# A change to a kernel

A Trainium2 kernel in raw Bass. Each change is traced through the code before it is run; then its result is given, and at the end why.

## The inputs

From the reference program:

~~~python
kernel_name = 'mk_macaron_d2_jaxref_r4_19f759'
~~~

The reference program's inputs, by name, type and shape:

~~~text
L0_attn_hidden_states: float32 [2, 2048, 256]
L0_attn_Wq: float32 [256, 256]
L0_attn_bq: float32 [256]
L0_attn_Wk: float32 [256, 256]
L0_attn_bk: float32 [256]
L0_attn_Wv: float32 [256, 256]
L0_attn_bv: float32 [256]
L0_attn_W1: float32 [256, 256]
L0_attn_b1: float32 [256]
L0_attn_W2: float32 [256, 16]
L0_attn_b2: float32 [16]
L0_ffn_wg: float32 [256, 8]
L0_ffn_W: float32 [8, 256, 256]
L0_ffn_b: float32 [8, 256]
L1_attn_W_in: float32 [256, 256]
L1_attn_b_in: float32 [256]
L1_attn_W_out: float32 [256, 256]
L1_attn_b_out: float32 [256]
L1_attn_decay: float32 []
L1_attn_mix: float32 []
L1_ffn_Wg: float32 [256, 8]
L1_ffn_bg: float32 [8]
L1_ffn_W1: float32 [8, 256, 256]
L1_ffn_b1: float32 [8, 256]
L1_ffn_W2: float32 [8, 256, 256]
L1_ffn_b2: float32 [8, 256]
~~~

## The kernel

This version passes the check below. Parts that the changes do not touch are left out, as marked.

~~~python
from contextlib import ExitStack
import numpy as np
import concourse.bass as bass
from concourse import mybir
ALU = mybir.AluOpType
ACT = mybir.ActivationFunctionType
AX_X = mybir.AxisListType.X
F32 = mybir.dt.float32
BF16 = mybir.dt.bfloat16
I32 = mybir.dt.int32
P = 128
B, S = 2, 2048
D = 256
KD = D // P
T = B * S
NT = T // P
TB = S // P
E = 8
# ... lines 19 to 24 stand in the diff
LN_EPS = 1e-5
STD_EPS = 1e-6
NORM_MIN = 1e-4
PHASES = ("moe0", "attn", "moe0", "moe1", "mixer", "moe1")
# ... lines 29 to 34 stand in the diff
    def __init__(self, eng, sem):
        self.eng, self.sem, self.n, self.seen = eng, sem, 0, {}
    def wait(self, *ticks):
        for tick in ticks:
            if tick is None:
                continue
            if isinstance(tick, list):
                self.wait(*tick)
                continue
            sem, value = tick
            if self.seen.get(sem.name, 0) < value:
                self.eng.wait_ge(sem, value)
                self.seen[sem.name] = value
    def done(self, instruction):
        instruction.then_inc(self.sem, 1)
        self.n += 1
        return (self.sem, self.n)
    def last(self):
        return (self.sem, self.n) if self.n else None
class Transfers:
    def __init__(self, queue, sems):
        self.queue, self.sems, self.count, self.i = queue, sems, [0] * len(sems), 0
    def start(self, issue):
        k = self.i % len(self.sems)
        self.i += 1
        self.queue.wait((self.sems[k], self.count[k]) if self.count[k] else None)
        issue().then_inc(self.sems[k], 16)
        self.count[k] += 16
        return (self.sems[k], self.count[k])
    def all(self):
        return [(s, c) for s, c in zip(self.sems, self.count) if c]
# ... lines 66 to 68 left out
def build(nc, ctx, a, out):
    def sb(name, shape, dt=F32):
        return ctx.enter_context(nc.sbuf_tensor(name, shape, dt))
# ... lines 72 to 77 left out
    sp = Queue(nc.sync, sem("sp_done"))
    loads = Transfers(sp, [sem(f"load{i}") for i in range(12)])
    stores = Transfers(sp, [sem(f"store{i}") for i in range(8)])
    scatters = Transfers(pool, [sem(f"scatter{i}") for i in range(8)])
    gathers = Transfers(pool, [sem(f"gather{i}") for i in range(8)])
    def load(dst, src, *after):
        sp.wait(*after)
        return loads.start(lambda: nc.sync.dma_start(dst, src))
# ... lines 86 to 116 stand in the diff
    ONESF = sb("ones_f", [P, P])
    HALF = sb("half_col", [P, 1])
# ... lines 119 to 135 stand in the diff
    def take_bank(choice=range(6)):
        choice = list(choice)
        b = choice[turn[0] % len(choice)]
        turn[0] += 1
        pe.wait(bank_free[b])
# ... lines 141 to 161 stand in the diff
                                                  allow_small_or_imprecise_dtypes=True)
    io(REV[:, :], [[-1, E]], E, 0)
# ... lines 164 to 199 stand in the diff
                bn_free[t % 8] = done = dve.done(nc.vector.bn_aggr(MV[:, t, :], STATS[:, t % 8, :]))
            act.wait(done, consts)
            lo, hi = g[0], g[-1] + 1
            root = act.done(nc.scalar.activation(SD[:, lo:hi], MV[:, lo:hi, 1], ACT.Sqrt, bias=EPS[:, 0:1]))
            return lo, hi, root
        pending = statistics(groups[0])
        for i, g in enumerate(groups):
            lo, hi, root = pending
            if i + 1 < len(groups):
                pending = statistics(groups[i + 1])
            dve.wait(root)
            dve.wait(dve.done(nc.vector.reciprocal(RSTD[:, lo:hi], SD[:, lo:hi])))
            for t in g:
                yield t, dve.done(nc.vector.tensor_scalar(dest(t), X[:, t, :], MV[:, t, 0:1], RSTD[:, t:t + 1],
                                                          ALU.subtract, ALU.mult))
# ... lines 215 to 234 stand in the diff
            pair = t // 2
            b = take_bank()
            pe.wait(tick)
# ... lines 238 to 241 left out
            turned = pe.done(ins)
            act.wait(turned, st["xtr_free"][pair % 3])
            evacuated[pair] = bank_free[b] = act.done(nc.scalar.activation(
# ... lines 245 to 370 stand in the diff
        def expert_pair(j):
            e = (2 * j) // (CAP // P)
            b = take_bank()
            pe.wait(xst_ready[j], weights)
# ... lines 375 to 377 left out
                                           start=(k == 0), stop=(k == KD - 1))
            xst_free[j % ring] = pe.done(ins)
            dve.wait(pe.last(), ys_free[j % ring], weights, st["arena_free"])
# ... lines 381 to 389 stand in the diff
            if j + 2 < n_pairs:
                fetch(j + 2)
# ... lines 392 to 402 stand in the diff
            at[0] += n
            assert at[0] <= ARENA_N
            return carve(at[0] - n, n, parts)
        ring = 3
# ... lines 407 to 413 stand in the diff
        YS = part(ring * 2 * D).rearrange("p (r i d) -> p r i d", r=ring, i=2)
        w_of = lambda name, k: a[name][:, k * P:(k + 1) * P, :].rearrange("e p f -> p e f")
        weights = [load(W[:, k, :].rearrange("p (e f) -> p e f", e=E), w_of(name, k), st["arena_free"])
                   for W, name in ((W1, "w1"), (W2, "w2")) for k in range(KD)]
        BR = carve(L1 + 2 * KD * E * D + E * D, E * D, 1)
        PART = carve(L1 + 2 * KD * E * D + 2 * E * D, E * D // 2, 1).bitcast(BF16)
        for n, name in enumerate(("b1", "b2")):
            got = load(BR, a[name], st["arena_free"], dve.last() if n else None)
            dve.wait(got, st["arena_free"])
            for i in range(3):
                dve.wait(dve.done(nc.vector.tensor_copy(PART, BR)))
                placed = load(B3[n][i:i + 1, :], PART, dve.last())
                if i < 2:
                    dve.wait(dve.done(nc.vector.tensor_tensor(BR, BR, PART, ALU.subtract)))
# ... lines 428 to 453 stand in the diff
            act.wait(*after)
            return act.done(nc.scalar.activation(o, i, ACT.Copy))
        def copy_dve(o, i, *after):
            dve.wait(*after)
            return dve.done(nc.vector.tensor_copy(o, i))
        def layer(j, SRC, W, bias, src):
            r = j % ring
            b = take_bank()
# ... lines 462 to 468 stand in the diff
                    nc.tensor.matmul(psum[b][:, i * D:(i + 1) * D], SRC[:, r, i, k, :], W[:, k, where],
                                     start=(k == 0), stop=False)
# ... lines 471 to 474 left out
        def first(j):
            b = layer(j, XST, W1, B3[0], "xst")
            act.wait(pe.last(), free["hs"][j % ring])
            ready["hs"][j] = bank_free[b] = act.done(nc.scalar.activation(
                HS[:, j % ring, :, :].rearrange("p i d -> p (i d)"), psum[b][:, :], ACT.Gelu))
        def second(j):
            b = layer(j, HT, W2, B3[1], "ht")
# ... lines 482 to 489 stand in the diff
            if 0 <= j - 1 < n_pairs:
                turn_pair(j - 1, "xs", "xst", XS, XST, copy_act)
            if 0 <= j - 2 < n_pairs:
                first(j - 2)
# ... lines 494 to 503 stand in the diff
        dve.wait(st["xn_free"])
        def dest(t):
            pair = (t - batch * TB) // 2
            dve.wait(st["xtr_free"][pair % 3])
            return LNR[:, pair % 3, t % 2, :]
        for t, tick in layernorm(list(range(batch * TB, (batch + 1) * TB)), dest):
            if t % 2 == 0:
                continue
            pair = (t - batch * TB) // 2
            b = take_bank()
            pe.wait(tick, consts)
# ... lines 515 to 519 left out
            act.wait(pe.last())
            bank_free[b] = act.done(nc.scalar.activation(
                XT[:, :, 2 * pair * P:2 * (pair + 1) * P], psum[b][:, :].rearrange("p (k c) -> p k c", k=KD), ACT.Copy))
            ticks[2 * pair] = ticks[2 * pair + 1] = bank_free[b]
# ... lines 524 to 529 stand in the diff
        at = [0]
        def part(n, parts=P):
            at[0] += n
            assert at[0] <= ARENA_N, at[0]
            return carve(at[0] - n, n, parts)
        VOP_F = part(TB * H * VP // 2)
        VOP = VOP_F.bitcast(BF16).rearrange("p (t h c) -> p t h c", t=TB, h=H)
# ... lines 537 to 541 left out
        HM = VOP_F[:, 0:2 * H * D].rearrange("p (s h l d) -> p s h l d", s=2, h=H, l=S // P)
# ... lines 543 to 564 left out
        free = st["arena_free"]
# ... lines 566 to 572 left out
        for q in (pe, dve, act):
            q.wait(wt, free)
        pool.wait(free)
# ... lines 576 to 583 left out
        def prepare(batch):
# ... lines 585 to 588 left out
            dve.wait(dve.done(nc.vector.tensor_reduce(MEANS, XT[:, :, :], AX_X, ALU.add)))
# ... lines 590 to 615 left out
            def turn_rows(i):
                s, c = steps[i]
                pe.wait(by_head[s])
                for half in range(2):
                    b = take_bank()
                    for j in range(2):
                        row = HM[:, s, 4 * c + 2 * half + j, :, :].rearrange("p l d -> p (l d)")
# ... lines 623 to 640 left out
            def score(i):
# ... lines 642 to 703 left out
            for g in range(TB // 4):
# ... lines 705 to 738 left out
                rows = lambda n: VOP[:, tt, :, n * VC:(n + 1) * VC].rearrange("p t h c -> p (t h) c")
                u = U[:, r, :, :, :].rearrange("p t h c -> p (t h) c")
                act.wait(whole, vop_free)
                hi = act.done(nc.scalar.activation(rows(0), u, ACT.Copy))
# ... lines 743 to 747 left out
                lo = dve.done(nc.vector.tensor_tensor(rows(2), u, rows(1), ALU.subtract))
# ... lines 749 to 757 left out
            dve.wait(pe.done(ins), cb_zero, act.last())
            bank_free[b] = dve.done(nc.vector.tensor_copy(CB[0:2 * DH, :], psum[b][0:2 * DH, 0:H]))
            return dict(q_stored=q_stored, z_read=z_read, nkt=nkt, parts=parts_done, cb=bank_free[b])
        def spread_q(hh, info):
            last = [sign_made[k] for k in sign_made if hh - 2 >= 0 and k // TB == hh - 2]
            act_dve = last + (info["z_read"] if hh % H < 2 else [])
            qb_ready[hh] = load(QB[:, hh % 2, :], zq_rows[hh, :].partition_broadcast(P), info["q_stored"], act_dve)
        def sign_tile(hh, kt, info):
            g = hh * TB + kt
            h = hh % H
            after = [qb_ready[hh], pe_tile.get(g - RING)]
            if kt in ACT_KT:
                act.wait(after, info["nkt"], info["parts"])
                sign_made[g] = act.done(nc.scalar.activation(SG[:, g % RING, :], QB[:, hh % 2, :], ACT.Sign,
                                                             bias=NKT[:, kt, h:h + 1]))
            else:
                dve.wait(after, info["nkt"], info["parts"])
                sign_made[g] = dve.done(nc.vector.tensor_scalar(SG[:, g % RING, :], QB[:, hh % 2, :], KTM[:, kt, h:h + 1],
                                                                0.5, ALU.is_gt, ALU.subtract))
        def accumulate(hh, kt, chunks, info):
            g = hh * TB + kt
            pe.wait(sign_made[g], info["parts"])
            for c in chunks:
                b = bank_of(hh, c)
                if kt == 0:
                    pe.wait(bank_free[b])
# ... lines 784 to 793 left out
        turned, summed = {}, {}
        def turn_back(hh, c):
            b = 6 + c % 2
            pe.wait(evac[hh, c], bank_free[b])
# ... lines 798 to 803 left out
        def sum_parts(hh, c):
            b = 6 + c % 2
            dve.wait(turned[hh, c], a_free[hh % 2])
# ... lines 807 to 810 left out
        def norm_first(hh):
# ... lines 812 to 814 left out
            pool.wait(pool.done(nc.gpsimd.tensor_tensor(N1[:, r, :], A[:, r, :, 2 * DH], q, ALU.mult)))
            norm[hh] = pool.done(nc.gpsimd.tensor_tensor(N2[:, r, :], N1[:, r, :], A[:, r, :, 2 * DH + 1], ALU.subtract))
            pool.wait(pool.done(nc.gpsimd.tensor_tensor(CT, A[:, r, :, 0:DH], q.unsqueeze(2).broadcast_to([P, TB, DH]),
                                                        ALU.mult)))
            pool.wait(pool.done(nc.gpsimd.tensor_tensor(CT, CT, A[:, r, :, DH:2 * DH], ALU.subtract)))
# ... lines 820 to 824 left out
        def add_context(hh):
            r, batch, h = hh % 2, hh // H, hh % H
            pool.wait(norm[hh])
            pool.wait(pool.done(nc.gpsimd.tensor_tensor(CT, CT, N1[:, r, :].unsqueeze(2).broadcast_to([P, TB, DH]), ALU.mult)))
# ... lines 829 to 841 left out
        for batch in range(B):
# ... lines 843 to 864 left out
            for t in range(batch * TB, (batch + 1) * TB):
                x_ready[t] = pool.last()
# ... lines 867 to 872 stand in the diff
        def part(n, parts=P):
            at[0] += n
            assert at[0] <= ARENA_N, at[0]
            return carve(at[0] - n, n, parts)
# ... lines 877 to 885 left out
        free = st["arena_free"]
# ... lines 887 to 892 left out
        for q in (pe, dve, act):
            q.wait(wt, free)
        dve.wait(dve.done(nc.vector.tensor_scalar(SCAL[:, 2:3], SCAL[:, 1:2], -1.0, 1.0, ALU.mult, ALU.add)))
        dve.wait(dve.done(nc.vector.memset(SHIFT[:, :, 0:1], 0.0)))
        tmp_free = [None] * 4
        for batch in range(B):
            xt = transposed(batch, XT, dve.last())
            dve.wait(xt, pe.last())
            dve.wait(dve.done(nc.vector.tensor_scalar(SHIFT[:, :, 1:S + 1], XT[:, :, :], SCAL[:, 2:3], None, ALU.mult)))
# ... lines 902 to 907 left out
            for m in range(KD):
                for c in range(S // BANK):
# ... lines 910 to 913 left out
                    act.wait(pe.done(ins), dve.last() if batch else None)
                    bank_free[b] = act.done(nc.scalar.activation(HT[:, m, c * BANK:(c + 1) * BANK], psum[b][:, :], ACT.Relu,
                                                                 bias=BIN[:, m:m + 1]))
                dve.wait(bank_free[b])
# ... lines 918 to 920 left out
            for pair in range(TB // 2):
# ... lines 922 to 933 left out
                pool.wait(bank_free[b])
                tmp_free[r] = pool.done(nc.gpsimd.tensor_tensor(X[:, t:t + 2, :], X[:, t:t + 2, :], TMPO[:, r, :, :], ALU.add))
                x_ready[t] = x_ready[t + 1] = tmp_free[r]
        st["xn_free"] = [pe.last(), dve.last()]
# ... lines 938 to 943 stand in the diff
    sp.wait(stores.all(), loads.all())
def kernel(**inputs):
# ... lines 946 to 948 left out
    column = lambda v: np.ascontiguousarray(v.reshape(KD, P).T)
# ... lines 950 to 970 left out
~~~

## The check

Each version is built for the chip and then run in the instruction-level simulator with its race detector on. The run must end, and the outputs must be finite and agree with the reference within bounds. A version can fail by a data race, a semaphore race, a deadlock, NaN or inf, wrong values, a read of memory that it has not written, or a refusal by the build. The simulator fills memory that was never written with NaN and refuses most reads of bytes that still belong to an earlier tile.

## Change 1, to the kernel above

~~~diff
--- before.py
+++ after.py
@@ -19,6 +19,10 @@
 CAP = T // E
 NJ0 = T // P
 NJ1 = 40
+RW = D + 4
+REGION = T + P
+SPARE = E * REGION
+GROUPS = ((0, 8), (8, 24), (24, 32))
 H = 16
 DH = D // H
 BANK = 512
@@ -29,6 +33,7 @@
 VC = 2 * DH + 2
 VP = 3 * VC
 RING = 6
+RING_X = 5
 AHEAD = 5
 ACT_KT = (1, 4, 6, 9, 11, 14)
 class Queue:
@@ -86,31 +91,32 @@
     def store(dst, src, *after):
         sp.wait(*after)
         return stores.start(lambda: nc.sync.dma_start(dst, src))
-    slots = nc.dram_tensor("slot_rows", [2 * T, D], F32, kind="Internal").ap()
-    y0 = nc.dram_tensor("moe0_rows", [NJ0 * P, D], F32, kind="Internal").ap()
-    y1 = nc.dram_tensor("moe1_rows", [NJ1 * P, D], F32, kind="Internal").ap()
+    dram = lambda name, rows, width: nc.dram_tensor(name, [rows, width], F32, kind="Internal").ap()
+    empty0 = dram("moe0_empty_slots", T, RW)
+    slots0 = dram("moe0_slots", 2 * T, RW)
+    slots1 = dram("moe1_slots", SPARE + (NJ1 - NT) * P, RW)
+    y_rows = dram("expert_rows", T + NJ1 * P, D)
     zq_rows = nc.dram_tensor("q_rows", [B * H, S], F32, kind="Internal").ap()
     X = sb("residual", [P, NT, D])
-    XN = sb("normed", [P, NT, D])
+    XN = sb("normed", [P, NT, RW])
     XTR = sb("normed_T", [P, 3, 2, KD, P])
     STATS = sb("ln_stats", [P, 8, 6])
     MV = sb("ln_mean_var", [P, NT, 2])
     SD = sb("ln_std", [P, NT])
     RSTD = sb("ln_rstd", [P, NT])
-    LG = sb("logits", [P, E, NT])
-    SC = sb("score", [P, E, NT])
-    OHF = sb("onehot", [P, E, NT])
-    OHB = sb("onehot_bf", [P, E, NT], BF16)
-    POS = sb("position", [P, E, NT])
-    CUM = sb("running", [P, E, NT])
-    TMP = sb("route_tmp", [P, E, NT])
+    GM = 16
+    LG, SC, OHF, POS, CUM, TMP = (sb(n, [P, E * GM]) for n in ("logits", "score", "onehot", "position", "running", "route_tmp"))
+    OHB = sb("onehot_bf", [P, E * GM], BF16)
+    CARRY = sb("routed_before", [P, E])
     sm = {n: sb("r_" + n, [P, NT]) for n in ("max", "rank", "den", "gate", "loc", "base", "keep", "slot")}
-    SLOT_S = sb("slot_scatter", [P, NT], I32)
-    SLOT_G = sb("slot_gather", [P, NT], I32)
+    SLOT = sb("slot_of_token", [P, NT], I32)
     CE = sb("tile_counts", [P, 4, E])
-    EXT = sb("expert_cmp", [P, NJ1, E])
-    EXF = sb("expert_f", [P, NJ1])
-    EXI = sb("expert_i", [P, NJ1], I32)
+    LE = sb("tile_cmp", [P, 3, NJ1, E])
+    TJ = sb("tile_f", [P, 4, NJ1])
+    EXI = sb("tile_expert", [P, NJ1], I32)
+    ROWI = sb("tile_row", [P, NJ1], I32)
+    PADI = sb("pad_rows", [P, E], I32)
+    PAD = sb("pad_source", [P, 1, RW])
     IDENT = sb("identity", [P, P])
     UTRI = sb("upper_bf", [P, P], BF16)
     ONESB = sb("ones_bf", [P, P], BF16)
@@ -119,17 +125,19 @@
     EPS = sb("eps", [P, 2])
     REV = sb("rank_of_expert", [P, E])
     ECOL = sb("expert_base", [P, E])
-    RESET = sb("scan_reset", [P, E, NT])
+    RESET = {n: sb(f"scan_reset{n}", [P, E, n]) for n in (8, 16)}
     TRASH = sb("trash_slot", [P, NT])
+    PART_ROW = sb("partition_number", [P, 1])
+    REGCOL = sb("expert_region", [P, E])
+    JROW = sb("tile_spare_row", [P, 2, NJ1])
     M128 = sb("tile_start", [P, NT])
     JCOL = sb("tile_index", [P, NJ1])
     SCH = sb("key_scale", [P, TB, H])
     WG0 = sb("wg0", [P, KD, E])
     WG1 = sb("wg1", [P, KD, E])
     BG1 = sb("bg1", [P, E])
-    ARENA_N = 31400
+    ARENA_N = 31232
     ARENA = sb("arena", [P, ARENA_N])
-    ZERO = XN
     psum = [ctx.enter_context(nc.psum_tensor(f"bank{i}", [P, BANK], F32)) for i in range(8)]
     bank_free = [None] * 8
     turn = [0]
@@ -141,21 +149,32 @@
         return b
     def carve(start, n, parts=P):
         return ARENA[0:parts, start:start + n]
-    nc.gpsimd.memset(ZERO[:, :, :], 0.0)
-    zeroed = pool.done(nc.gpsimd.memset(IDENT[:, :], 0.0))
+    x_rows = a["x"].rearrange("(t p) d -> p t d", p=P)
+    x_ready = [None] * NT
+    for lo, hi in ((0, 4), (4, 8), (8, 16), (16, 24), (24, 32)):
+        tick = load(X[:, lo:hi, :], x_rows[:, lo:hi, :])
+        for t in range(lo, hi):
+            x_ready[t] = tick
+    wg_ready = [load(WG0[:, :, :], a["wg0"].rearrange("(k p) e -> p k e", p=P)),
+                load(WG1[:, :, :], a["wg1"].rearrange("(k p) e -> p k e", p=P)),
+                load(BG1[:, :], a["bg1"].partition_broadcast(P))]
+    nc.gpsimd.memset(IDENT[:, :], 0.0)
     nc.gpsimd.memset(UTRI[:, :], 1.0)
     nc.gpsimd.memset(ONESB[:, :], 1.0)
     nc.gpsimd.memset(ONESF[:, :], 1.0)
     nc.gpsimd.memset(HALF[:, :], 0.5)
     nc.gpsimd.memset(EPS[:, 0:1], LN_EPS)
     nc.gpsimd.memset(EPS[:, 1:2], STD_EPS)
-    nc.gpsimd.memset(RESET[:, :, :], 1.0)
+    nc.gpsimd.memset(PAD[:, :, :], 0.0)
+    for n in RESET:
+        nc.gpsimd.memset(RESET[n][:, :, :], 1.0)
     pool.wait(pool.done(nc.gpsimd.memset(SCH[:, :, :], 2.0)))
     nc.gpsimd.affine_select(out=IDENT[:, :], in_=IDENT[:, :], compare_op=ALU.not_equal, fill=1.0, base=0,
                             pattern=[[-1, P]], channel_multiplier=1)
     nc.gpsimd.affine_select(out=UTRI[:, :], in_=UTRI[:, :], compare_op=ALU.is_ge, fill=0.0, base=-1,
                             pattern=[[1, P]], channel_multiplier=-1)
-    nc.gpsimd.memset(RESET[:, :, 0:1], 0.0)
+    for n in RESET:
+        nc.gpsimd.memset(RESET[n][:, :, 0:1], 0.0)
     for t in ACT_KT:
         nc.gpsimd.memset(SCH[:, t, :], 1.0)
     io = lambda ap, pat, base, cm: nc.gpsimd.iota(ap, pattern=pat, base=base, channel_multiplier=cm,
@@ -164,36 +183,51 @@
     io(ECOL[:, :], [[CAP, E]], 0, 0)
     io(TRASH[:, :], [[P, NT]], T, 1)
     io(M128[:, :], [[P, NT]], 0, 0)
-    consts = pool.done(io(JCOL[:, :], [[1, NJ1]], 0, 0))
-    slots_zeroed = [
-        store(slots[0:T, :].rearrange("(t p) d -> p t d", p=P), ZERO[:, :, :], zeroed),
-        store(slots[T:NJ1 * P, :].rearrange("(t p) d -> p t d", p=P), ZERO[:, 0:NJ1 - NT, :]),
-    ]
-    x_rows = a["x"].rearrange("(t p) d -> p t d", p=P)
-    x_ready = [None] * NT
-    for g in range(4):
-        tick = load(X[:, 8 * g:8 * g + 8, :], x_rows[:, 8 * g:8 * g + 8, :])
-        for t in range(8 * g, 8 * g + 8):
-            x_ready[t] = tick
-    wg_ready = [load(WG0[:, :, :], a["wg0"].rearrange("(k p) e -> p k e", p=P)),
-                load(WG1[:, :, :], a["wg1"].rearrange("(k p) e -> p k e", p=P)),
-                load(BG1[:, :], a["bg1"].partition_broadcast(P))]
+    io(PART_ROW[:, :], [[0, 1]], 0, 1)
+    io(REGCOL[:, :], [[REGION, E]], 0, 0)
+    number = lambda ap: ap[:, :, D:D + 1].bitcast(I32)[:, :, 0]
+    io(number(PAD), [[0, 1]], T, 1)
+    io(JCOL[:, :], [[1, NJ1]], 0, 0)
+    io(JROW[:, 1, :], [[P, NJ1]], SPARE - NT * P, 0)
+    consts = pool.done(io(JROW[:, 0, :], [[P, NJ1]], 0, 0))
+    tiles = lambda ap: ap.rearrange("(t p) d -> p t d", p=P)
+    EMPTY = carve(ARENA_N - NT * RW, NT * RW).rearrange("p (t d) -> p t d", d=RW)
+    pool.wait(pool.done(nc.gpsimd.memset(EMPTY, 0.0)))
+    emptied = pool.done(io(number(EMPTY), [[P, NT]], T, 1))
+    first_slots = store(tiles(slots0[0:T, :]), EMPTY, emptied)
+    empty_made = []
+    def fill_scratch():
+        spares = EMPTY[:, 0:NJ1 - NT, :]
+        empty_made.append(store(tiles(empty0), EMPTY))
+        ready = [store(tiles(slots1[SPARE:SPARE + (NJ1 - NT) * P, :]), spares),
+                 store(tiles(y_rows[0:T, :]), EMPTY[:, :, 0:D])]
+        st["slots_free"] = ready[:1]
+        st["y_free"] = ready
     st = {
-        "xn_free": list(slots_zeroed),
-        "slots_written": list(slots_zeroed),
-        "slots_read": [],
-        "y_read": [],
+        "xn_free": [],
+        "empty0": first_slots,
+        "slots_free": [],
+        "y_free": [],
         "arena_free": [],
         "xtr_free": [None] * 3,
     }
     def everything():
         return [q.last() for q in (pe, dve, act, pool)] + loads.all() + stores.all() + scatters.all() + gathers.all()
+    def empty_slots():
+        sp.wait(st["slots_free"], empty_made)
+        st["empty0"] = stores.start(lambda: nc.sync.dma_start(slots0[0:T, :], empty0))
+    x_pending = [None] * NT
+    def current(t):
+        if x_pending[t] is not None:
+            update, x_pending[t] = x_pending[t], None
+            update()
+        return x_ready[t]
     def layernorm(tiles, dest, group=8):
         groups = [tiles[i:i + group] for i in range(0, len(tiles), group)]
         def statistics(g):
             ticks = []
             for t in g:
-                dve.wait(x_ready[t], bn_free[t % 8])
+                dve.wait(current(t), bn_free[t % 8])
                 ticks.append(dve.done(nc.vector.bn_stats(STATS[:, t % 8, :], X[:, t, :])))
             for t, tick in zip(g, ticks):
                 dve.wait(tick)
@@ -215,20 +249,96 @@
     bn_free = [None] * 8
     def route(kind, WG):
         dve.wait(st["xn_free"])
-        logit_bank = 7
-        pe.wait(bank_free[logit_bank], wg_ready, consts)
-        normed = [None] * NT
-        evacuated = {}
+        pool.wait(st["xn_free"])
+        numbered = pool.done(nc.gpsimd.iota(number(XN), pattern=[[P, NT]], base=0, channel_multiplier=1))
+        pe.wait(bank_free[6], bank_free[7], wg_ready, consts)
+        normed, evacuated, logits_made = [None] * NT, {}, {}
+        slots = slots0 if kind == "moe0" else slots1
+        dve.wait(st.get("carry_read"))
+        dve.wait(dve.done(nc.vector.memset(CARRY[:, :], 0.0)), consts)
         def logits(pair):
             slot = pair % 3
-            pe.wait(evacuated[pair])
+            group = [i for i, (lo, hi) in enumerate(GROUPS) if lo <= 2 * pair < hi][0]
+            bank = 6 + group % 2
+            pe.wait(evacuated[pair], bank_free[bank])
             for i in range(2):
-                t = 2 * pair + i
+                t = 2 * pair + i - GROUPS[group][0]
                 for k in range(KD):
-                    ins = nc.tensor.matmul(psum[logit_bank][:, t * E:(t + 1) * E], XTR[:, slot, i, k, :], WG[:, k, :],
+                    ins = nc.tensor.matmul(psum[bank][:, t * E:(t + 1) * E], XTR[:, slot, i, k, :], WG[:, k, :],
                                            start=(k == 0), stop=(k == KD - 1))
-            st["xtr_free"][slot] = pe.done(ins)
-        for t, tick in layernorm(list(range(NT)), lambda t: XN[:, t, :]):
+            st["xtr_free"][slot] = logits_made[group] = pe.done(ins)
+        def step(ins):
+            dve.wait(dve.done(ins))
+        def place(group):
+            lo, hi = GROUPS[group]
+            n = hi - lo
+            view = lambda ap: ap[:, 0:E * n].rearrange("p (e t) -> p e t", e=E)
+            line = lambda ap: ap[:, 0:E * n]
+            by_tile = lambda ap: ap[:, 0:E * n].rearrange("p (e t) -> p t e", e=E)
+            over_e = lambda ap: ap[:, lo:hi].unsqueeze(1).broadcast_to([P, E, n])
+            over_t = lambda ap: ap.unsqueeze(2).broadcast_to([P, E, n])
+            col = {name: ap[:, lo:hi] for name, ap in sm.items()}
+            bank = 6 + group % 2
+            dve.wait(logits_made[group])
+            raw = psum[bank][:, 0:n * E].rearrange("p (t e) -> p e t", e=E)
+            if kind == "moe1":
+                step(nc.vector.tensor_tensor(view(LG), raw, over_t(BG1[:, :]), ALU.add))
+            else:
+                step(nc.vector.tensor_copy(view(LG), raw))
+            bank_free[bank] = dve.last()
+            step(nc.vector.tensor_reduce(col["max"], by_tile(LG), AX_X, ALU.max))
+            step(nc.vector.tensor_tensor(view(TMP), view(LG), over_e(sm["max"]), ALU.is_equal))
+            step(nc.vector.tensor_tensor(view(SC), view(TMP), over_t(REV[:, :]), ALU.mult))
+            step(nc.vector.tensor_reduce(col["rank"], by_tile(SC), AX_X, ALU.max))
+            step(nc.vector.tensor_tensor(view(OHB), view(SC), over_e(sm["rank"]), ALU.is_equal))
+            pe.wait(dve.last())
+            b = take_bank()
+            before, total = psum[b][:, 0:E * n], psum[b][:, E * n:2 * E * n]
+            nc.tensor.matmul(before, UTRI[:, :], line(OHB), start=True, stop=True)
+            counted = pe.done(nc.tensor.matmul(total, ONESB[:, :], line(OHB), start=True, stop=True))
+            step(nc.vector.tensor_copy(line(OHF), line(OHB)))
+            grown = None
+            if kind == "moe0":
+                step(nc.vector.tensor_tensor(view(TMP), view(LG), over_e(sm["max"]), ALU.subtract))
+                act.wait(dve.last())
+                grown = act.done(nc.scalar.activation(line(SC), line(TMP), ACT.Exp))
+            dve.wait(counted, grown)
+            step(nc.vector.tensor_tensor_scan(line(CUM), RESET[n][:, :, :].rearrange("p e t -> p (e t)"), total, 0.0,
+                                              ALU.mult, ALU.add))
+            step(nc.vector.tensor_tensor(line(POS), line(CUM), total, ALU.subtract))
+            step(nc.vector.tensor_tensor(line(POS), line(POS), before, ALU.add))
+            bank_free[b] = dve.last()
+            step(nc.vector.tensor_tensor(view(POS), view(POS), over_t(CARRY[:, :]), ALU.add))
+            step(nc.vector.tensor_tensor(CARRY[:, :], CARRY[:, :], view(CUM)[:, :, n - 1], ALU.add))
+            if kind == "moe0":
+                step(nc.vector.tensor_tensor(view(TMP), view(OHF), view(POS), ALU.mult))
+                step(nc.vector.tensor_reduce(col["loc"], by_tile(TMP), AX_X, ALU.add))
+                step(nc.vector.tensor_tensor(view(TMP), view(OHF), over_t(ECOL[:, :]), ALU.mult))
+                step(nc.vector.tensor_reduce(col["base"], by_tile(TMP), AX_X, ALU.add))
+                step(nc.vector.tensor_scalar(col["keep"], col["loc"], float(CAP), None, ALU.is_lt))
+                step(nc.vector.tensor_tensor(col["slot"], col["loc"], col["base"], ALU.add))
+                step(nc.vector.tensor_tensor(col["base"], col["slot"], TRASH[:, lo:hi], ALU.subtract))
+                step(nc.vector.tensor_tensor(col["base"], col["base"], col["keep"], ALU.mult))
+                step(nc.vector.tensor_tensor(SLOT[:, lo:hi], col["base"], TRASH[:, lo:hi], ALU.add))
+                slots_ready = dve.last()
+                step(nc.vector.tensor_reduce(col["den"], by_tile(SC), AX_X, ALU.add))
+                step(nc.vector.reciprocal(col["gate"], col["den"]))
+                step(nc.vector.tensor_tensor(col["gate"], col["gate"], col["keep"], ALU.mult))
+                step(nc.vector.tensor_scalar(col["gate"], col["gate"], 0.5, None, ALU.mult))
+            else:
+                step(nc.vector.tensor_tensor(view(POS), view(POS), over_t(REGCOL[:, :]), ALU.add))
+                step(nc.vector.tensor_tensor(view(TMP), view(OHF), view(POS), ALU.mult))
+                step(nc.vector.tensor_reduce(col["slot"], by_tile(TMP), AX_X, ALU.add))
+                step(nc.vector.tensor_copy(SLOT[:, lo:hi], col["slot"]))
+                slots_ready = dve.last()
+            pool.wait(slots_ready, numbered, st["slots_free"], st["empty0"] if kind == "moe0" else None)
+            for t in range(lo, hi):
+                pool.wait(normed[t])
+                scatters.start(lambda: nc.gpsimd.indirect_dma_start(
+                    out=slots, out_offset=bass.IndirectOffsetOnAxis(ap=SLOT[:, t:t + 1], axis=0),
+                    in_=XN[:, t, :], in_offset=None))
+        pending = list(range(len(GROUPS)))
+        for t, tick in layernorm(list(range(NT)), lambda t: XN[:, t, 0:D]):
             normed[t] = tick
             if t % 2 == 0:
                 continue
@@ -245,126 +355,95 @@
                 XTR[:, pair % 3, :, :, :].rearrange("p i k c -> p (i k c)"), psum[b][:, :], ACT.Copy))
             if pair >= 1:
                 logits(pair - 1)
+            if pending and t + 1 >= GROUPS[pending[0]][1] + 4:
+                place(pending.pop(0))
         logits(NT // 2 - 1)
-        last_logits = pe.last()
-        def step(ins):
-            dve.wait(dve.done(ins))
-        by_tile = lambda ap: ap.rearrange("p e t -> p t e")
-        over_e = lambda ap: ap.unsqueeze(1).broadcast_to([P, E, NT])
-        over_t = lambda ap: ap.unsqueeze(2).broadcast_to([P, E, NT])
-        dve.wait(last_logits)
-        raw = psum[logit_bank][:, 0:NT * E].rearrange("p (t e) -> p e t", e=E)
-        if kind == "moe1":
-            step(nc.vector.tensor_tensor(LG[:, :, :], raw, over_t(BG1[:, :]), ALU.add))
-        else:
-            step(nc.vector.tensor_copy(LG[:, :, :], raw))
-        bank_free[logit_bank] = dve.last()
-        step(nc.vector.tensor_reduce(sm["max"][:, :], by_tile(LG[:, :, :]), AX_X, ALU.max))
-        step(nc.vector.tensor_tensor(TMP[:, :, :], LG[:, :, :], over_e(sm["max"][:, :]), ALU.is_equal))
-        step(nc.vector.tensor_tensor(SC[:, :, :], TMP[:, :, :], over_t(REV[:, :]), ALU.mult))
-        step(nc.vector.tensor_reduce(sm["rank"][:, :], by_tile(SC[:, :, :]), AX_X, ALU.max))
-        step(nc.vector.tensor_tensor(OHB[:, :, :], SC[:, :, :], over_e(sm["rank"][:, :]), ALU.is_equal))
-        pe.wait(dve.last())
-        b = take_bank()
-        flat = OHB[:, :, :].rearrange("p e t -> p (e t)")
-        nc.tensor.matmul(psum[b][:, 0:E * NT], UTRI[:, :], flat, start=True, stop=True)
-        counted = pe.done(nc.tensor.matmul(psum[b][:, E * NT:2 * E * NT], ONESB[:, :], flat, start=True, stop=True))
-        step(nc.vector.tensor_copy(OHF[:, :, :], OHB[:, :, :]))
+        while pending:
+            place(pending.pop(0))
         if kind == "moe0":
-            step(nc.vector.tensor_tensor(TMP[:, :, :], LG[:, :, :], over_e(sm["max"][:, :]), ALU.subtract))
-            act.wait(dve.last())
-            grown = act.done(nc.scalar.activation(SC[:, :, :], TMP[:, :, :], ACT.Exp))
-        before, total = psum[b][:, 0:E * NT], psum[b][:, E * NT:2 * E * NT]
-        line = lambda ap: ap[:, :, :].rearrange("p e t -> p (e t)")
-        dve.wait(counted)
-        step(nc.vector.tensor_tensor_scan(line(CUM), line(RESET), total, 0.0, ALU.mult, ALU.add))
-        step(nc.vector.tensor_tensor(line(POS), line(CUM), total, ALU.subtract))
-        step(nc.vector.tensor_tensor(line(POS), line(POS), before, ALU.add))
-        bank_free[b] = dve.last()
-        slots_ready = {}
-        if kind == "moe0":
-            dve.wait(grown)
-            step(nc.vector.tensor_reduce(sm["den"][:, :], by_tile(SC[:, :, :]), AX_X, ALU.add))
-            step(nc.vector.tensor_tensor(TMP[:, :, :], OHF[:, :, :], POS[:, :, :], ALU.mult))
-            step(nc.vector.tensor_reduce(sm["loc"][:, :], by_tile(TMP[:, :, :]), AX_X, ALU.add))
-            step(nc.vector.tensor_tensor(TMP[:, :, :], OHF[:, :, :], over_t(ECOL[:, :]), ALU.mult))
-            step(nc.vector.tensor_reduce(sm["base"][:, :], by_tile(TMP[:, :, :]), AX_X, ALU.add))
-            step(nc.vector.tensor_scalar(sm["keep"][:, :], sm["loc"][:, :], float(CAP), None, ALU.is_lt))
-            step(nc.vector.tensor_tensor(sm["slot"][:, :], sm["loc"][:, :], sm["base"][:, :], ALU.add))
-            step(nc.vector.tensor_tensor(sm["base"][:, :], sm["slot"][:, :], TRASH[:, :], ALU.subtract))
-            step(nc.vector.tensor_tensor(sm["base"][:, :], sm["base"][:, :], sm["keep"][:, :], ALU.mult))
-            step(nc.vector.tensor_tensor(SLOT_S[:, :], sm["base"][:, :], TRASH[:, :], ALU.add))
-            step(nc.vector.tensor_tensor(SLOT_G[:, :], sm["slot"][:, :], sm["keep"][:, :], ALU.mult))
-            slots_ready = dve.last()
-            step(nc.vector.reciprocal(sm["gate"][:, :], sm["den"][:, :]))
-            step(nc.vector.tensor_tensor(sm["gate"][:, :], sm["gate"][:, :], sm["keep"][:, :], ALU.mult))
-            step(nc.vector.tensor_scalar(sm["gate"][:, :], sm["gate"][:, :], 0.5, None, ALU.mult))
-            return normed, slots_ready, slots_ready, None
-        cnt = CUM[:, :, NT - 1:NT].broadcast_to([P, E, NT])
-        step(nc.vector.tensor_tensor(TMP[:, :, :], cnt, over_e(M128[:, :]), ALU.is_gt))
-        step(nc.vector.tensor_reduce(CE[:, 0, :], TMP[:, :, :], AX_X, ALU.add))
+            return scatters.all(), dve.last()
+        over_j = lambda ap: ap.unsqueeze(1).broadcast_to([P, NJ1, E])
+        tile_j = JCOL[:, :].unsqueeze(2).broadcast_to([P, NJ1, E])
+        cnt = CARRY[:, :]
+        counts = LE[:, 0, 0:NT, :].rearrange("p t e -> p e t")
+        step(nc.vector.tensor_tensor(CE[:, 0, :], cnt, REGCOL[:, :], ALU.add))
+        step(nc.vector.tensor_scalar(PADI[:, :], CE[:, 0, :], PART_ROW[:, 0:1], None, ALU.add))
+        pool.wait(dve.last())
+        for e in range(E):
+            scatters.start(lambda: nc.gpsimd.indirect_dma_start(
+                out=slots, out_offset=bass.IndirectOffsetOnAxis(ap=PADI[:, e:e + 1], axis=0),
+                in_=PAD[:, 0, :], in_offset=None))
+        step(nc.vector.tensor_tensor(counts, cnt.unsqueeze(2).broadcast_to([P, E, NT]),
+                                     M128[:, :].unsqueeze(1).broadcast_to([P, E, NT]), ALU.is_gt))
+        step(nc.vector.tensor_reduce(CE[:, 0, :], counts, AX_X, ALU.add))
         step(nc.vector.tensor_tensor_scan(CE[:, 1, :], ONESF[:, 0:E], CE[:, 0, :], 0.0, ALU.mult, ALU.add))
         step(nc.vector.tensor_tensor(CE[:, 2, :], CE[:, 1, :], CE[:, 0, :], ALU.subtract))
-        step(nc.vector.tensor_scalar(CE[:, 3, :], CE[:, 2, :], float(P), None, ALU.mult))
-        step(nc.vector.tensor_tensor(POS[:, :, :], POS[:, :, :], over_t(CE[:, 3, :]), ALU.add))
-        step(nc.vector.tensor_tensor(TMP[:, :, :], OHF[:, :, :], POS[:, :, :], ALU.mult))
-        step(nc.vector.tensor_reduce(sm["slot"][:, :], by_tile(TMP[:, :, :]), AX_X, ALU.add))
-        step(nc.vector.tensor_copy(SLOT_S[:, :], sm["slot"][:, :]))
-        slots_ready = dve.last()
-        step(nc.vector.tensor_tensor(EXT[:, :, :], CE[:, 1, :].unsqueeze(1).broadcast_to([P, NJ1, E]),
-                                     JCOL[:, :].unsqueeze(2).broadcast_to([P, NJ1, E]), ALU.is_le))
-        step(nc.vector.tensor_reduce(EXF[:, :], EXT[:, :, :], AX_X, ALU.add))
-        step(nc.vector.tensor_scalar(EXI[:, :], EXF[:, :], float(E - 1), None, ALU.min))
-        return normed, slots_ready, slots_ready, dve.last()
-    def scatter_rows(normed, slots_ready):
-        pool.wait(slots_ready, st["slots_read"], st["slots_written"], consts)
+        step(nc.vector.tensor_tensor(LE[:, 1, :, :], over_j(CE[:, 1, :]), tile_j, ALU.is_le))
+        step(nc.vector.tensor_reduce(TJ[:, 0, :], LE[:, 1, :, :], AX_X, ALU.add))
+        step(nc.vector.tensor_scalar(EXI[:, :], TJ[:, 0, :], float(E - 1), None, ALU.min))
+        step(nc.vector.tensor_scalar(CE[:, 3, :], CE[:, 2, :], -float(P), None, ALU.mult))
+        step(nc.vector.tensor_tensor(CE[:, 3, :], CE[:, 3, :], REGCOL[:, :], ALU.add))
+        step(nc.vector.tensor_tensor(LE[:, 2, :, :], over_j(CE[:, 2, :]), tile_j, ALU.is_le))
+        step(nc.vector.tensor_tensor(LE[:, 0, :, :], LE[:, 2, :, :], LE[:, 1, :, :], ALU.subtract))
+        step(nc.vector.tensor_reduce(TJ[:, 1, :], LE[:, 0, :, :], AX_X, ALU.add))
+        step(nc.vector.tensor_tensor(LE[:, 2, :, :], LE[:, 0, :, :], over_j(CE[:, 3, :]), ALU.mult))
+        step(nc.vector.tensor_reduce(TJ[:, 2, :], LE[:, 2, :, :], AX_X, ALU.add))
+        step(nc.vector.tensor_tensor(TJ[:, 3, :], JROW[:, 0, :], JROW[:, 1, :], ALU.subtract))
+        step(nc.vector.tensor_tensor(TJ[:, 3, :], TJ[:, 3, :], TJ[:, 1, :], ALU.mult))
+        step(nc.vector.tensor_tensor(TJ[:, 3, :], TJ[:, 3, :], JROW[:, 1, :], ALU.add))
+        step(nc.vector.tensor_tensor(ROWI[:, :], TJ[:, 3, :], TJ[:, 2, :], ALU.add))
+        return scatters.all(), dve.last()
+    def return_rows(YS_tile, number_of, *after):
+        pool.wait(*after, st["y_free"])
+        return gathers.start(lambda: nc.gpsimd.indirect_dma_start(
+            out=y_rows, out_offset=bass.IndirectOffsetOnAxis(ap=number_of, axis=0), in_=YS_tile, in_offset=None))
+    def add_rows(scale):
+        back = gathers.all()
+        last = []
+        for g in range(4):
+            got = load(XN[:, 8 * g:8 * g + 8, 0:D], tiles(y_rows[8 * g * P:8 * (g + 1) * P, :]), back)
+            last.append(got)
+            for t in range(8 * g, 8 * g + 8):
+                def update(t=t, got=got):
+                    dve.wait(got)
+                    x_ready[t] = dve.done(nc.vector.scalar_tensor_tensor(
+                        out=X[:, t, :], in0=XN[:, t, 0:D], scalar=scale(t), in1=X[:, t, :], op0=ALU.mult, op1=ALU.add))
+                x_pending[t] = update
+        st["y_free"] = last
+        st["xn_free"] = []
+    def add_everything():
         for t in range(NT):
-            pool.wait(normed[t])
-            scatters.start(lambda: nc.gpsimd.indirect_dma_start(
-                out=slots, out_offset=bass.IndirectOffsetOnAxis(ap=SLOT_S[:, t:t + 1], axis=0),
-                in_=XN[:, t, :], in_offset=None))
-        st["slots_written"] = scatters.all()
-        return scatters.all()
-    def gather_rows(rows, index, stored, scattered, scale):
-        pool.wait(stored, scattered)
-        ticks = []
-        for t in range(NT):
-            ticks.append(gathers.start(lambda: nc.gpsimd.indirect_dma_start(
-                out=XN[:, t, :], out_offset=None, in_=rows,
-                in_offset=bass.IndirectOffsetOnAxis(ap=index[:, t:t + 1], axis=0))))
-        for t in range(NT):
-            dve.wait(ticks[t])
-            x_ready[t] = dve.done(nc.vector.scalar_tensor_tensor(
-                out=X[:, t, :], in0=XN[:, t, :], scalar=scale(t), in1=X[:, t, :], op0=ALU.mult, op1=ALU.add))
-        st["y_read"] = gathers.all()
-        st["xn_free"] = [x_ready[NT - 1]]
+            current(t)
     def moe0():
         WT = carve(0, KD * E * D).rearrange("p (k e f) -> p k e f", k=KD, e=E)
         BB = carve(4096, E * D).rearrange("p (e f) -> p e f", e=E)
         ring = 3
-        XS = carve(6144, ring * 2 * D).rearrange("p (r i d) -> p r i d", r=ring, i=2)
-        XST = carve(6144 + 1536, ring * 2 * D).rearrange("p (r i k c) -> p r i k c", r=ring, i=2, k=KD)
-        YS = carve(6144 + 3072, ring * 2 * D).rearrange("p (r i d) -> p r i d", r=ring, i=2)
+        XS = carve(9216, RING_X * 2 * RW).rearrange("p (r i d) -> p r i d", r=RING_X, i=2)
+        XST = carve(6144, ring * 2 * D).rearrange("p (r i k c) -> p r i k c", r=ring, i=2, k=KD)
+        YS = carve(6144 + 1536, ring * 2 * D).rearrange("p (r i d) -> p r i d", r=ring, i=2)
         weights = [load(WT[:, k, :, :], a["w0t"][:, k * P:(k + 1) * P, :].rearrange("e p f -> p e f"), st["arena_free"])
                    for k in range(KD)]
         weights.append(load(BB[:, :, :], a["b0"].partition_broadcast(P)))
-        normed, slots_ready, index_ready, _ = route("moe0", WG0)
-        gate_ready = dve.last()
-        scattered = scatter_rows(normed, slots_ready)
-        xs_free, xst_free, ys_free = [None] * ring, [None] * ring, [None] * ring
+        if st["empty0"] is None:
+            empty_slots()
+        if not empty_made:
+            fill_scratch()
+        scattered, gate_ready = route("moe0", WG0)
+        st["empty0"] = None
+        xs_free, xst_free, ys_free = [None] * RING_X, [None] * ring, [None] * ring
         n_pairs = NJ0 // 2
-        rows = lambda ap, j: ap[2 * j * P:2 * (j + 1) * P, :].rearrange("(i p) d -> p i d", p=P)
-        xs_ready, xst_ready, stored = {}, {}, []
+        xs_ready, xst_ready = {}, {}
         def fetch(j):
-            xs_ready[j] = load(XS[:, j % ring, :, :], rows(slots, j), scattered, xs_free[j % ring])
+            xs_ready[j] = load(XS[:, j % RING_X, :, :], tiles(slots0[2 * j * P:2 * (j + 1) * P, :]), scattered,
+                               xs_free[j % RING_X])
         def turn_pair(j):
             b = take_bank()
             pe.wait(xs_ready[j])
             for i in range(2):
                 for k in range(KD):
                     ins = nc.tensor.transpose(psum[b][:, (2 * i + k) * P:(2 * i + k + 1) * P],
-                                              XS[:, j % ring, i, k * P:(k + 1) * P], IDENT[:, :])
-            xs_free[j % ring] = pe.done(ins)
+                                              XS[:, j % RING_X, i, k * P:(k + 1) * P], IDENT[:, :])
+            pe.done(ins)
             act.wait(pe.last(), xst_free[j % ring], st["arena_free"])
             xst_ready[j] = bank_free[b] = act.done(nc.scalar.activation(
                 XST[:, j % ring, :, :, :].rearrange("p i k c -> p (i k c)"), psum[b][:, :], ACT.Copy))
@@ -381,9 +460,10 @@
             bank_free[b] = dve.done(nc.vector.tensor_tensor(
                 YS[:, j % ring, :, :], psum[b][:, :].rearrange("p (i f) -> p i f", i=2),
                 BB[:, e, :].unsqueeze(1).broadcast_to([P, 2, D]), ALU.add))
-            ys_free[j % ring] = store(rows(y0, j), YS[:, j % ring, :, :], bank_free[b], st["y_read"])
-            stored.append(ys_free[j % ring])
-        for j in range(min(2, n_pairs)):
+            ys_free[j % ring] = [return_rows(YS[:, j % ring, i, :], XS[:, j % RING_X, i, D:D + 1].bitcast(I32),
+                                             bank_free[b], xs_ready[j]) for i in range(2)]
+            xs_free[j % RING_X] = ys_free[j % ring]
+        for j in range(2):
             fetch(j)
         turn_pair(0)
         for j in range(n_pairs):
@@ -392,11 +472,9 @@
             if j + 1 < n_pairs:
                 turn_pair(j + 1)
             expert_pair(j)
-        st["slots_read"] = list(xs_ready.values())[-12:]
-        dve.wait(gate_ready)
-        pool.wait(index_ready)
-        gather_rows(y0, SLOT_G, stored[-8:], scattered, lambda t: sm["gate"][:, t:t + 1])
-    L1 = 10752
+        st["slots_free"] = scattered + list(xs_ready.values())[-12:]
+        add_rows(lambda t: sm["gate"][:, t:t + 1])
+    L1 = 9216 + RING_X * 2 * RW
     def moe1():
         at = [L1]
         def part(n, parts=P):
@@ -407,7 +485,7 @@
         W1 = part(KD * E * D).rearrange("p (k n) -> p k n", k=KD)
         W2 = part(KD * E * D).rearrange("p (k n) -> p k n", k=KD)
         B3 = [part(E * D // 2, 3).bitcast(BF16) for _ in range(2)]
-        XS = part(ring * 2 * D).rearrange("p (r i d) -> p r i d", r=ring, i=2)
+        XS = part(RING_X * 2 * RW).rearrange("p (r i d) -> p r i d", r=RING_X, i=2)
         XST = part(ring * 2 * D).rearrange("p (r i k c) -> p r i k c", r=ring, i=2, k=KD)
         HS = part(ring * 2 * D).rearrange("p (r i d) -> p r i d", r=ring, i=2)
         HT = part(ring * 2 * D).rearrange("p (r i k c) -> p r i k c", r=ring, i=2, k=KD)
@@ -428,26 +506,33 @@
                 dve.wait(placed)
                 weights.append(placed)
         scratch_free = weights[-1]
-        normed, slots_ready, index_ready, experts_ready = route("moe1", WG1)
-        scattered = scatter_rows(normed, slots_ready)
+        if not empty_made:
+            fill_scratch()
+        scattered, tiles_ready = route("moe1", WG1)
         n_pairs = NJ1 // 2
-        rows = lambda ap, j: ap[2 * j * P:2 * (j + 1) * P, :].rearrange("(i p) d -> p i d", p=P)
-        free = {n: [None] * ring for n in ("xs", "xst", "hs", "ht", "ys")}
+        free = {n: [None] * RING_X for n in ("xs", "xst", "hs", "ht", "ys")}
         ready = {n: {} for n in ("xs", "xst", "hs", "ht")}
-        stored, column = [], {}
+        column = {}
         act.wait(scratch_free)
         dve.wait(scratch_free)
         def fetch(j):
-            ready["xs"][j] = load(XS[:, j % ring, :, :], rows(slots, j), scattered, free["xs"][j % ring], scratch_free)
+            sp.wait(tiles_ready)
+            ready["xs"][j] = []
+            for i in range(2):
+                row = nc.sync.value_load(ROWI[0:1, 2 * j + i:2 * j + i + 1], min_val=0, max_val=SPARE + (NJ1 - NT - 1) * P)
+                ready["xs"][j].append(load(XS[:, j % RING_X, i, :], slots1[bass.ds(row, P), :], scattered,
+                                           free["xs"][j % RING_X], scratch_free))
         def turn_pair(j, src, dst, SRC, DST, copy):
-            r = j % ring
+            r, rs = j % ring, j % (RING_X if src == "xs" else ring)
             b = take_bank()
             pe.wait(ready[src][j])
             for i in range(2):
                 for k in range(KD):
                     ins = nc.tensor.transpose(psum[b][:, (2 * i + k) * P:(2 * i + k + 1) * P],
-                                              SRC[:, r, i, k * P:(k + 1) * P], IDENT[:, :])
-            free[src][r] = pe.done(ins)
+                                              SRC[:, rs, i, k * P:(k + 1) * P], IDENT[:, :])
+            turned = pe.done(ins)
+            if src != "xs":
+                free[src][r] = turned
             ready[dst][j] = bank_free[b] = copy(DST[:, r, :, :, :].rearrange("p i k c -> p (i k c)"), psum[b][:, :],
                                                 pe.last(), free[dst][r])
         def copy_act(o, i, *after):
@@ -462,7 +547,7 @@
             pe.wait(ready[src][j], weights)
             for i in range(2):
                 if (j, i) not in column:
-                    pe.wait(experts_ready)
+                    pe.wait(tiles_ready)
                     column[j, i] = nc.tensor.value_load(EXI[0:1, 2 * j + i:2 * j + i + 1], min_val=0, max_val=E - 1) * D
                 where = bass.ds(column[j, i], D)
                 for k in range(KD):
@@ -482,8 +567,9 @@
             dve.wait(pe.last(), free["ys"][j % ring])
             bank_free[b] = dve.done(nc.vector.tensor_copy(YS[:, j % ring, :, :].rearrange("p i d -> p (i d)"),
                                                           psum[b][:, :]))
-            free["ys"][j % ring] = store(rows(y1, j), YS[:, j % ring, :, :], bank_free[b], st["y_read"])
-            stored.append(free["ys"][j % ring])
+            free["ys"][j % ring] = free["xs"][j % RING_X] = [
+                return_rows(YS[:, j % ring, i, :], XS[:, j % RING_X, i, D:D + 1].bitcast(I32),
+                            bank_free[b], ready["xs"][j]) for i in range(2)]
         for j in range(n_pairs + 3):
             if j < n_pairs:
                 fetch(j)
@@ -494,10 +580,10 @@
             if 0 <= j - 3 < n_pairs:
                 turn_pair(j - 3, "hs", "ht", HS, HT, copy_dve)
                 second(j - 3)
-        st["slots_read"] = list(ready["xs"].values())[-12:]
-        pool.wait(index_ready)
-        gather_rows(y1, SLOT_S, stored[-8:], scattered, lambda t: 0.5)
+        st["slots_free"] = scattered + [x for j in range(n_pairs - 6, n_pairs) for x in ready["xs"][j]]
+        add_rows(lambda t: 0.5)
     def transposed(batch, XT, xt_free):
+        act.wait([x_ready[t] for t in range(NT)])
         LNR = XTR[:, :, :, :, :].rearrange("p r i k c -> p r i (k c)")
         ticks = [None] * TB
         act.wait(xt_free)
@@ -524,6 +610,9 @@
         return ticks
     def attention():
         xn = XN[:, :, :].rearrange("p t d -> p (t d)")
+        add_everything()
+        if "moe0" in PHASES[PHASES.index("attn"):]:
+            empty_slots()
         XT = xn[:, 0:4096].rearrange("p (k n) -> p k n", k=KD)
         PT = xn[:, 4096:6144].rearrange("p (r m n) -> p r m n", r=2, m=KD)
         GT = xn[:, 6144:8192].rearrange("p (r m n) -> p r m n", r=2, m=KD)
@@ -867,6 +956,7 @@
         st["xn_free"] = [pe.last(), act.last()]
     def mixer():
         xn = XN[:, :, :].rearrange("p t d -> p (t d)")
+        add_everything()
         XT = xn[:, 0:4096].rearrange("p (k n) -> p k n", k=KD)
         INP = xn[:, 4096:8192].rearrange("p (k n) -> p k n", k=KD)
         at = [0]
@@ -938,6 +1028,7 @@
     for phase in PHASES:
         {"moe0": moe0, "attn": attention, "moe1": moe1, "mixer": mixer}[phase]()
         st["arena_free"] = everything()
+    add_everything()
     o_rows = out.rearrange("(t p) d -> p t d", p=P)
     for g in range(4):
         store(o_rows[:, 8 * g:8 * g + 8, :], X[:, 8 * g:8 * g + 8, :], [x_ready[t] for t in range(8 * g, 8 * g + 8)])
~~~

### Trace

1. Hunks in order.
 - Constants: RW=260, REGION=4224, SPARE=33792, GROUPS, RING_X=5.
 - DRAM: `empty0`, `slots0`, `slots1`, `y_rows`. SBUF: XN becomes [P,32,260], smaller routing tiles, CARRY, LE, TJ, ROWI, PADI, PAD.
 - Constants: RESET[8], RESET[16], PART_ROW, REGCOL, JROW; ARENA_N=31232; `ZERO = XN` removed.
 - Setup: x loads first, the XN memset removed, PAD and EMPTY made, `fill_scratch` added.
 - `empty_slots`, `current`, and lazy `x_pending` updates.
 - `route`: row numbers in column D, logits in banks 6/7, `place` per group, scatters inside.
 - moe1 tail: PADI scatters, ROWI; `return_rows`, `add_rows`, `add_everything`.
 - moe0/moe1: XS ring 5, return by indirect scatter, dynamic `slots1` loads.
 - `transposed` waits for x_ready; attention, mixer and the end call `add_everything`.

2. Space. Bytes per partition: X 32768, XN 33280, XTR 6144, STATS/MV/SD/RSTD 704, six routing tiles 3072, OHB 256, CARRY 32, sm 1024, SLOT 128, CE 128, LE 3840, TJ 640, EXI+ROWI 320, PADI 32, PAD 1040. Running total 83408. IDENT/UTRI/ONESB/ONESF 1536, HALF and EPS 12, REV/ECOL 64, RESET 768, TRASH/PART_ROW/REGCOL/JROW/M128/JCOL 772, SCH 1024, WG0/WG1/BG1 160, ARENA 124928. Total 212672. The Trainium skill, on SBUF size, gives about 208 KiB usable, 212992. That leaves over 100 bytes; rounding each tensor to 32 bytes adds about 96, so it fits.

3. Arena. moe0: XST 6144..7680, YS ..9216, XS 9216..11816. moe1 starts at L1=11816 and adds 8192+2048+2600+4*1536=18984, ending at 30800, under 31232. EMPTY is 22912..31232, clear of moe0; later phases wait `everything()`, which holds the stores. Attention's and mixer's full sums are in left-out lines.

4. Banks. Group 0 (tiles 0-7) uses bank 6, group 1 bank 7, group 2 bank 6. `place(0)` runs at t=11, after logits(4), needing pair 3. Group 2 first writes at logits(12), t=27; `pe.wait(evacuated[pair], bank_free[bank])` then holds place(0)'s read tick. place(1) at t=27 needs pair 11, already issued. place(2) follows logits(15). The PE work that DVE waits on is fed by norms already issued, so no cycle forms.

5. Routing arithmetic. RESET[n] restarts the scan per expert; POS adds CARRY before CARRY grows by `view(CUM)[:, :, n - 1]`. Tile row for a real tile is j*128 - start*128 + region; for a spare it is SPARE-4096+128j. At least 32 tiles are real, so j=32 gives SPARE and j=39 gives SPARE+896, exactly max_val. ROWI values stay under 2^24, exact in fp32. Pads cover cnt..cnt+127, enough for the last tile.

6. Is the number column rewritten under a live scatter? `numbered` waits only xn_free, empty after add_rows. Pool earlier ran `pool.wait(*after, ...)` with xs_ready, and that load waited `scattered`. The order is transitive. SLOT and PADI rewrites by DVE follow `dve.wait(got)`, whose load waited `back`.

7. Ring reuse. moe1 fetch(5) waits free["xs"][0], set by second(0) at j=3. moe0 fetch(5), at j=3, uses slot 0, released by expert_pair(0). YS waits on its gather ticks. No stall.

8. Lazy updates. In moe1 after moe0, update t reads gate[:, t]; moe1's place writes max, rank and slot, never gate. `current(t)` precedes both bn_stats and the XN overwrite on DVE. For attention and mixer, `act.wait([x_ready[t] for t in range(NT)])` protects XT's first write.

9. Duplicate destinations. `io(number(PAD), [[0, 1]], T, 1)` gives T+p for every expert, and spare tile 32 has T+p as well. Return scatters of different tiles can then write y_rows row T+p, while eight gather semaphores allow several in flight. Indices are unique inside one DMA, as the Trainium skill's DMA page asks. Across DMAs nothing orders these writes, and it says DMAs through one engine are unordered. The rows are never read (`add_rows` reads below T). This is a possible write-write race, first reachable in moe1, phase 4.

10. Who writes all 260 columns of XN? The scatter reads `in_=XN[:, t, :]`. Before it, layernorm writes `XN[:, t, 0:D]`, columns 0..255. `number(XN)` is `ap[:, :, D:D + 1]`, column 256 alone. Columns 257, 258 and 259 have no writer: `nc.gpsimd.memset(ZERO[:, :, :], 0.0)`, which used to cover XN, is gone, and no new memset names XN. EMPTY and PAD are cleared in full, but those are other tiles. So the first scatter of the first moe0, t=0, reads 12 bytes per partition that were never written, NaN in the simulator, and carries them into slots0.

11. Does anything downstream hide it? slots0 has full 260-float rows, the XS load takes the full row, PE reads 0:256 and the index reads 256. The filler reaches no arithmetic or output. The read itself still happens for all 32 tiles on every schedule. For rows 0..T of slots0, the ordered `first_slots` store beforehand does not help, since the scatter's source is XN. add_rows loads also cover only 0:D.

12. Operand legality. `return_rows` uses a [P,1] int32 index and a [P,256] source. value_load on SP follows `sp.wait(tiles_ready)`. GpSimd touches no PSUM in new lines. The empty0 to slots0 copy waits slots_free and empty_made, and the second moe0 waits its tick.

13. Weighing. Synchronisation of rings, banks and lazy updates closes. Two faults stand: the scatter source with three unwritten columns, certain and in the first phase, and the shared trash rows in y_rows, later. The first is expected to be met first, as a read of never-written SBUF. The doubt is that the bytes are only copied and never used, so a check confined to compute operands would let them through.

Verdict before the run: it reads memory that it has not written, or goes out of bounds (chance of passing: 42 in 100).

### Result

The version read memory that it had not written, or went out of bounds.

~~~text
RuntimeError: Attempt to read data for sbuf tensor normed (id: 7) accessed memory that's partially uninitialized
~~~

## Trying a fix

Step 10 found it: the message's tensor `normed` is `XN`, and its uninitialized part is columns 257 to 259 under the scatter source `XN[:, t, :]`. One clear of `D + 1:RW` at setup supplies them for every later scatter; `PAD` and `EMPTY` are already cleared in full.

~~~diff
--- before.py
+++ after.py
@@ -167,4 +167,5 @@
     nc.gpsimd.memset(EPS[:, 1:2], STD_EPS)
     nc.gpsimd.memset(PAD[:, :, :], 0.0)
+    nc.gpsimd.memset(XN[:, :, D + 1:RW], 0.0)
     for n in RESET:
         nc.gpsimd.memset(RESET[n][:, :, :], 1.0)
~~~

The clear precedes `numbered` on Pool, and every row scatter waits for that tick, so all 260 columns are written before the first read. It overlaps neither the norms in `0:D` nor the number in column 256, and takes no space. Later scratch use leaves the bytes written. The remaining risk is step 9's shared rows from T upward, which this fault hid, and the left-out phase lines. Passing is still somewhat more likely than not. Chance of passing: 66 in 100.

The patched version failed with a data race.

~~~text
RaceCondition: Single-core race (core 0)
WRITE(expert_rows) without proper synchronization with prior op WRITE(expert_rows) that updates gather6 to 144, but this WRITE only waited on gather6 >= 128. Both are SDMA packets (numbered per (queue, engine) ring, over the whole run, in the order their producers registered them): prior is packet #174 on SWDGE queue 0 (qPoolDynamic) engine 5; current is packet #177 on SWDGE queue 0 (qPoolDynamic) engine 0: different SDMA engines of one queue, and nothing but a waited semaphore orders packets across engines. Remedy: wait the earlier DMA's semaphore before issuing the later one, or keep every p [cut]
[cut]
~~~

### A second try, on top of the first

The first fault is gone; step 9's, which it hid, now shows. `gather6` rises 16 per use. Two runs of `moe0` return 64 tiles, eight uses, so 128; the rise to 144 is the return of tile 6 in the first `moe1`. A later return waited only for 128, and both write `expert_rows`. Packets #174 and #177 lie on engines 5 and 0, so nothing else orders them. The set-off line is `io(number(PAD), [[0, 1]], T, 1)`: every expert's pads carry T+p, and spare tile 32 does too. The rest of the message is cut. Spares own T to T+1023, so expert e needs T+1024+128e+p. Eight copies of `PAD` take 7280 bytes more, far more than is left, so its number is rewritten before each pad scatter, once earlier scatters have read it.

~~~diff
--- before.py
+++ after.py
@@ -372,4 +372,7 @@
         pool.wait(dve.last())
         for e in range(E):
+            pool.wait(scatters.all())
+            pool.wait(pool.done(nc.gpsimd.iota(number(PAD), pattern=[[0, 1]], base=T + (NJ1 - NT + e) * P,
+                                               channel_multiplier=1)))
             scatters.start(lambda: nc.gpsimd.indirect_dma_start(
                 out=slots, out_offset=bass.IndirectOffsetOnAxis(ap=PADI[:, e:e + 1], axis=0),
~~~

Each return in a `moe1` now names rows that no other return of that phase names; the highest is 6143, below the 9216 rows of `y_rows`. Pool's added waits depend only on scatters and Pool's own iota already issued, so they close no cycle, and no space is added. Phases are separated by `y_free`. Still unproved are the rest of the first `moe1`, the mixer, the second `moe1` and the final sums, partly in left-out lines; two `moe0` phases and attention were passed without a report. Chance of passing: 82 in 100.

The patched version passed the check.

The run passes: both reported faults are gone. It does not show the patch on a chip, where the patched version was not run. The patch cures the shared rows, as expert `e` and each spare tile now have their own. It gives up the overlap of the pad scatters: `pool.wait(scatters.all())` drains token scatters too, though only the earlier pad scatter reads `PAD`. The first `io(number(PAD), ...)` is now redundant.

## Why change 1 failed

The rule comes from the check: a DMA's read must cover only written bytes, even when it only copies. In the passing kernel XN had D columns, all written by layernorm, and `ZERO = XN` was memset at the start.

The second rule: the check wants two DMAs' writes to the same bytes ordered, for instance by a wait on the earlier one's semaphore, direct or through a chain of waits, even if nobody reads them. Before the change, results went out by plain stores to distinct rows, `rows(y1, j)`.

On a chip this fault, the unwritten read, would likely be harmless (not run): the filler goes into `slots0` and XS, but the transposes use columns 0 to 255 and the index uses `D:D + 1`, so only the checker objects.

The trace in hindsight. Step 10 decided the first fault and step 9 the second. The recount agrees on 212672 bytes of SBUF, moe1's arena ending at 30800, and 12 unwritten bytes per partition under each scatter of the first `moe0`. The first result settles the doubt in step 13: a scatter that only copies is checked too.

Step 9 called its fault a possible race, first reachable in phase 4. The first try's run reported it there, though no instruction reads the rows from T upward. Its sentence that nothing orders these writes across DMAs is too wide: `Transfers.start` waits for the last use of the semaphore that it takes, so returns eight or more apart are ordered, and only returns fewer than eight apart can race. In the patched version the spares keep T to T+1023 and the pads take T+1024 to T+2047.

Step 3 left attention's and mixer's arena sums to left-out lines; the passing run raised nothing there.

To carry over. When a row is widened to carry an extra field and an initial memset of that buffer is removed, list the writers of every column before the first full-width DMA read, alignment filler included. When that field is a destination row, give unused rows distinct numbers too, or order the DMAs that write the same row.
